# A change to a kernel

A Trainium2 kernel in Tile for eight cores. Each change is traced through the code before it is run; then its result is given, and at the end why.

## The inputs

From the reference program:

~~~python
kernel_name = 'mk_seq_postln_d1_jaxref_r8_36180f'
~~~

The reference program's inputs, by name, type and shape, before any split over the cores:

~~~text
L0_attn_x: bfloat16 [8, 1024, 128]
L0_attn_cos: bfloat16 [256, 128]
L0_attn_sin: bfloat16 [256, 128]
L0_attn_Wq: bfloat16 [128, 1024]
L0_attn_Wk: bfloat16 [128, 3072]
L0_attn_Wv: bfloat16 [128, 3072]
L0_attn_Wb: bfloat16 [128, 24]
L0_attn_Wa: bfloat16 [128, 8]
L0_attn_A_log: bfloat16 [8]
L0_attn_dt_bias: bfloat16 [8]
L0_attn_conv_q: bfloat16 [1024, 4]
L0_attn_conv_k: bfloat16 [3072, 4]
L0_attn_conv_v: bfloat16 [3072, 4]
L0_attn_Wg: bfloat16 [128, 1024]
L0_attn_rms_weight: bfloat16 [128]
L0_attn_Wo: bfloat16 [1024, 128]
L0_ffn_centroids: bfloat16 [8, 128]
L0_ffn_Wp: bfloat16 [128, 128]
L0_ffn_bp: bfloat16 [128]
L0_ffn_W1: bfloat16 [8, 128, 512]
L0_ffn_b1: bfloat16 [8, 512]
L0_ffn_W2: bfloat16 [8, 512, 128]
L0_ffn_b2: bfloat16 [8, 128]
~~~

## The kernel

This version passes the check below. Parts that the changes do not touch are left out, as marked.

~~~python
import numpy as np
import concourse.bass as bass
from concourse import mybir
AF = mybir.ActivationFunctionType
ALU = mybir.AluOpType
F32 = mybir.dt.float32
BF = mybir.dt.bfloat16
def input_shard_spec():
    return {"L0_attn_x": (("core_a", "core_b", "hbm"), None, None)}
class _Rec:
    def __init__(self):
        self.ops = None
        self.psum = []
    def wrap(self, eng, kind):
        rec = self
        class W:
            def __getattr__(_, name):
                f = getattr(eng, name)
                def call(*a, **k):
                    if rec.ops is None:
                        return f(*a, **k)
                    outs_ = [x for x in ([k["out"]] if "out" in k else [a[0]]) + [k.get("accum_out")] if x is not None]
                    ins_ = [x for x in list(a[0 if "out" in k else 1:]) + [v for n_, v in k.items() if n_ not in ("out", "accum_out")] if hasattr(x, "tensor")]
                    rec.ops.append((kind, _cost(kind, name, a, k), lambda: f(*a, **k), [x.tensor.name for x in outs_], [x.tensor.name for x in ins_]))
                return call
        return W()
def _n(ap):
    n = 1
    for d in ap.shape[1:]:
        n *= d
    return n
def _cost(kind, name, a, k):
# ... lines 33 to 36 left out
    if kind == "PE":
        f = 4 if a[1].dtype == F32 else 1
        return max(0.027, 0.003 + 0.000516 * n * f)
    if kind == "A":
        src = a[1]
        psum = src.dtype == F32
        extra = 0.093 if not isinstance(k.get("bias", 0.0), float) else 0.0
        return (0.051 if psum else 0.093) + 0.000833 * n + extra + (0.09 if "accum_out" in k else 0.0)
    if kind == "V":
        if name == "tensor_copy" and a[1].dtype == BF:
            return 0.067 + 0.00026 * n
        return 0.065 + 0.00104 * n
    if k.get("op") == ALU.pow:
        return 0.34 + 0.16 * n
    return 0.04 + (0.001 if name == "tensor_copy" else 0.0019) * n
def _masks():
# ... lines 53 to 56 left out
    P = {}
# ... lines 58 to 82 left out
def kernel(tc, ins, outs):
    nc = tc.nc
    REC = _Rec()
    V, A, G, PE, SY = (REC.wrap(e, k) for e, k in ((nc.vector, "V"), (nc.scalar, "A"), (nc.gpsimd, "G"), (nc.tensor, "PE"), (nc.sync, "SY")))
    out = outs[0]
    masks, moff = _masks()
    NM = masks.shape[1]
    mtab = nc.inline_tensor(masks)
    NS, NH = 8, 8
    KB, VB, QB = 0, 3072, 6144
    from contextlib import ExitStack
    with ExitStack() as es:
        P = lambda name, bufs, **k: es.enter_context(tc.sbuf_pool(name=name, bufs=bufs, **k))
        PS = lambda name, bufs: es.enter_context(tc.psum_pool(name=name, bufs=bufs))
# ... lines 97 to 103 left out
        def pst(pool, shape, name):
            if REC.ops is not None:
                t_ = pool.tile(shape, F32, name=name, tag="t")
                REC.psum.append((pool, t_[:].tensor.name))
                return t_
            return pool.tile(shape, F32, name=name, tag="t")
        cex = cst.tile([128, 3], F32, name="cex")
        for i_, v_ in enumerate((0.5, -0.5, -1.0)):
            V.memset(cex[:, i_:i_ + 1], v_)
        def powr(dst, src, ex):
            i_ = {0.5: 0, -0.5: 1, -1.0: 2}[ex]
            e_ = cex[0:src.shape[0], i_:i_ + 1]
            while len(e_.shape) < len(src.shape):
                e_ = e_.unsqueeze(len(e_.shape))
            G.tensor_tensor(dst, src, e_.to_broadcast(list(src.shape)), op=ALU.pow)
        def bc(ap, n):
            return ap.unsqueeze(len(ap.shape)).to_broadcast(list(ap.shape) + [n])
        WP = cst.tile([128, 4, 7168], BF, name="wp")
        Wba = cst.tile([128, 32], BF, name="wba")
        Wg = cst.tile([128, 1024], BF, name="wg")
        Wo = cst.tile([128, 8, 128], BF, name="wo")
        b2n = cst.tile([8, 128], BF, name="b2n")
        identt = cst.tile([128, 128], F32, name="identt")
        ident = identt[:]
        idb = cst.tile([128, 128], BF, name="idb")
        i32b = cst.tile([128, 32], BF, name="i32b")
        selb = cst.tile([128, 32], BF, name="selb")
        m32b = cst.tile([128, 32], BF, name="m32b")
        rowm = cst.tile([128, 2], F32, name="rowm")
        onesb = cst.tile([128, 128], BF, name="onesb")
        onesf = cst.tile([1, 128], F32, name="onesf")
        cmean = cst.tile([128, 1], BF, name="cmean")
        xT = cst.tile([128, 3 + 1024], BF, name="xT")
        sg2 = cst.tile([128, 8, 8, 4], F32, name="sg2")
        ea = cst.tile([128, 256], F32, name="ea")
        wR = cst.tile([128, 256], F32, name="wR")
        dec = cst.tile([128, 256], BF, name="dec")
        D8 = cst.tile([128, 256, 8], BF, name="D8")
        D3 = cst.tile([128, 256, 3], BF, name="D3")
        fB = cst.tile([128, 256], F32, name="fB")
        b1T = cst.tile([128, 32], F32, name="b1T")
        Wpf = cst.tile([128, 136], F32, name="wpf")
        bpf = cst.tile([1, 136], F32, name="bpf")
        cnb = cst.tile([128, 2, 8], F32, name="cnb")
        TTb = [cst.tile([128, 16, 128], BF, name=f"TT{i}") for i in range(1)]
        bd = cst.tile([128, 16, 128], BF, name="bd")
        T64b = [cst.tile([64, 16, 64], BF, name=f"T64{i}") for i in range(1)]
        VTb = [cst.tile([128, 4, 16, 4, 8], BF, name=f"VT{i}") for i in range(1)]
        srcs = {"k": ("L0_attn_Wk", "L0_attn_conv_k", KB), "v": ("L0_attn_Wv", "L0_attn_conv_v", VB), "q": ("L0_attn_Wq", "L0_attn_conv_q", QB)}
        kinds = (("k", 0), ("k", 1), ("k", 2), ("q", 0), ("v", 0), ("v", 1), ("v", 2))
        o2 = cst.tile([128, 8, 4, 4, 8], BF, name="o2")
        V.memset(o2[:, :, :, 0:3, :], 1.0)
        xin = ins["L0_attn_x"]
        with tc.sbuf_pool(name="st", bufs=1) as st, tc.sbuf_pool(name="st2", bufs=2) as st2, tc.sbuf_pool(name="wl", bufs=3) as wl:
            MK = st.tile([128, NM], F32, name="masks")
            SY.dma_start(out=MK[:], in_=mtab[:, :])
            m = lambda k: MK[:, moff[k][0]:moff[k][0] + moff[k][1]]
            xn = st.tile([128, 8, 128], BF, name="xn")
            SY.dma_start(out=xn[:], in_=xin[0].rearrange("(s p) d -> p s d", p=128))
            SY.dma_start(out=Wba[:, 0:24], in_=ins["L0_attn_Wb"][:, :])
            SY.dma_start(out=Wba[:, 24:32], in_=ins["L0_attn_Wa"][:, :])
            dtA = st.tile([128, 2, 8], BF, name="dta")
            SY.dma_start(out=dtA[:, 0, :], in_=ins["L0_attn_dt_bias"][:].partition_broadcast(128))
            SY.dma_start(out=dtA[:, 1, :], in_=ins["L0_attn_A_log"][:].partition_broadcast(128))
            for hg in range(2):
                for bi, (kd, n) in enumerate(kinds):
                    wn, cn, base = srcs[kd]
                    co = n * 1024 + hg * 512
                    wraw = wl.tile([128, 512], BF, name="wraw")
                    cb = wl.tile([128, 512, 4], BF, name="cb")
# ... lines 174 to 181 left out
            b1n = st.tile([32, 128], BF, name="b1n")
            SY.dma_start(out=b1n[:], in_=ins["L0_ffn_b1"][:, :].rearrange("e (k f) -> (e k) f", f=128))
            SY.dma_start(out=b2n[:], in_=ins["L0_ffn_b2"][:, :])
            rmsn = st.tile([1, 128], BF, name="rmsn")
            SY.dma_start(out=rmsn[:], in_=ins["L0_attn_rms_weight"][:].unsqueeze(0))
            cen = st.tile([8, 128], BF, name="cen")
            SY.dma_start(out=cen[:], in_=ins["L0_ffn_centroids"][:, :])
            Wpb = st.tile([128, 128], BF, name="wpb")
            SY.dma_start(out=Wpb[:], in_=ins["L0_ffn_Wp"][:, :])
            bpr = st.tile([1, 128], BF, name="bpr")
# ... lines 192 to 199 left out
            moffb = st.tile([128, 3], BF, name="moffb")
# ... lines 201 to 210 left out
            xrep = st.tile([128, 32, 4, 4, 8], BF, name="xrep")
# ... lines 212 to 220 left out
            zS = st.tile([128, 32, 32], F32, name="zS")
# ... lines 222 to 226 left out
            eb = st.tile([128, 32, 24], F32, name="eb")
            A.activation(eb[:], zS[:, :, 0:24], AF.Tanh, scale=0.5)
            V.tensor_scalar(eb[:], eb[:], 1.0, None, op0=ALU.add)
            ebv = eb[:].rearrange("p c (n h) -> p c n h", n=3)
            V.tensor_tensor(ebv, ebv, m("SELN").unsqueeze(1).unsqueeze(3).to_broadcast([128, 32, 3, 8]), op=ALU.mult)
            V.tensor_tensor(ebv[:, :, 0, :], ebv[:, :, 0, :], ebv[:, :, 1, :], op=ALU.add)
            for s in range(NS):
                V.tensor_tensor(sg2[:, s].rearrange("p h c -> p c h"), ebv[:, s * 4:s * 4 + 4, 0, :], ebv[:, s * 4:s * 4 + 4, 2, :], op=ALU.add)
            za = st.tile([128, 32, 8], F32, name="za")
            V.tensor_tensor(za[:], zS[:, :, 24:32], dtA[:, 0, :].unsqueeze(1).to_broadcast([128, 32, 8]), op=ALU.add)
            zb = st.tile([128, 32, 8], F32, name="zb")
            V.scalar_tensor_tensor(zb[:], za[:], -1.0, za[:], op0=ALU.mult, op1=ALU.max)
            A.activation(zb[:], zb[:], AF.Exp, scale=-1.0)
            eA = st.tile([128, 8], F32, name="eA")
            A.activation(eA[:], dtA[:, 1, :], AF.Exp)
            A.activation(zb[:], zb[:], AF.Ln, bias=1.0)
            V.tensor_scalar(za[:], za[:], 0.0, None, op0=ALU.max)
            V.tensor_tensor(za[:], za[:], zb[:], op=ALU.add)
            V.tensor_scalar(eA[:], eA[:], -1.0, None, op0=ALU.mult)
            V.tensor_tensor(za[:], za[:], eA[:].unsqueeze(1).to_broadcast([128, 32, 8]), op=ALU.mult)
            gg = st.tile([128, 8, 8, 4], F32, name="gg")
            for s in range(NS):
                V.tensor_scalar(gg[:, s].rearrange("p h c -> p c h"), za[:, s * 4:s * 4 + 4, :], -104.0, None, op0=ALU.max)
            ggf = gg[:].rearrange("p s h c -> p (s h c)")
            for (mn, dst) in (("LT", ea), ("LGq", wR), ("L1", dec), ("LB", fB)):
                pg = pst(ps_pre, [128, 256], "pg")
                PE.matmul(pg[:], m(mn), ggf, start=True, stop=True)
                A.activation(dst[:], pg[:], AF.Exp)
            V.tensor_scalar(wR[:], wR[:], rowm[:, 0:1], None, op0=ALU.mult)
            for q in range(4):
                r8 = st2.tile([128, 64, 8], F32, name="r8")
                V.tensor_tensor(r8[:], ggf[:, q * 64:q * 64 + 64].unsqueeze(2).to_broadcast([128, 64, 8]), m("R8").unsqueeze(1).to_broadcast([128, 64, 8]), op=ALU.mult)
                pg = pst(ps_pre, [128, 64, 8], "pg8")
                PE.matmul(pg[:].rearrange("p a b -> p (a b)"), m("LB"), r8[:].rearrange("p a b -> p (a b)"), start=True, stop=True)
                A.activation(D8[:, q * 64:q * 64 + 64, :], pg[:], AF.Exp)
            for q in range(2):
                r3 = st2.tile([128, 128, 3], F32, name="r3")
                V.tensor_tensor(r3[:], ggf[:, q * 128:q * 128 + 128].unsqueeze(2).to_broadcast([128, 128, 3]), m("R3").unsqueeze(1).to_broadcast([128, 128, 3]), op=ALU.mult)
                pg = pst(ps_pre, [128, 128, 3], "pg3")
                PE.matmul(pg[:].rearrange("p a b -> p (a b)"), m("LG"), r3[:].rearrange("p a b -> p (a b)"), start=True, stop=True)
                A.activation(D3[:, q * 128:q * 128 + 128, :], pg[:], AF.Exp)
                V.tensor_tensor(D3[:, q * 128:q * 128 + 128, :], D3[:, q * 128:q * 128 + 128, :], moffb[:].unsqueeze(1).to_broadcast([128, 128, 3]), op=ALU.mult)
            pb = pst(ps_post, [128, 32], "pb1")
            PE.matmul(pb[:], b1n[:], idb[0:32, 0:32], start=True, stop=True)
            V.tensor_copy(b1T[:], pb[:])
            pr = pst(ps_post, [128, 1], "prm")
            PE.matmul(pr[:], rmsn[:], onesb[0:1, 0:1], start=True, stop=True)
            rmsT = st.tile([128, 1], F32, name="rmsT")
            V.tensor_copy(rmsT[:], pr[:])
            V.tensor_scalar(Wo[:], Wo[:], rmsT[:, 0:1], None, op0=ALU.mult)
            cf = st.tile([8, 128], F32, name="cf")
            V.tensor_copy(cf[:], cen[:])
            cj = st.tile([8, 128], F32, name="cj")
            cn2 = st.tile([8, 4], F32, name="cn2")
            V.tensor_tensor(cj[:], cf[:], cf[:], op=ALU.mult)
            V.reduce_sum(cn2[:, 0:1], cj[:], axis=mybir.AxisListType.X)
            powr(cn2[:, 1:2], cn2[:, 0:1], 0.5)
            V.tensor_scalar(cn2[:, 1:2], cn2[:, 1:2], 1e-7, None, op0=ALU.max)
            V.reciprocal(cn2[:, 2:3], cn2[:, 1:2])
            V.tensor_scalar(cn2[:, 2:3], cn2[:, 2:3], 0.95, 1.0, op0=ALU.mult, op1=ALU.min)
            V.tensor_scalar(cf[:], cf[:], cn2[:, 2:3], None, op0=ALU.mult)
            V.tensor_tensor(cj[:], cf[:], cf[:], op=ALU.mult)
            V.reduce_sum(cn2[:, 3:4], cj[:], axis=mybir.AxisListType.X)
            V.tensor_scalar(cn2[:, 3:4], cn2[:, 3:4], 0.99, None, op0=ALU.min)
            V.tensor_copy(Wpf[:, 0:128], Wpb[:])
            pw = pst(ps_post, [128, 128], "pw")
            PE.matmul(pw[:], Wpf[:, 0:128], ident, start=True, stop=True)
            WpT = st.tile([128, 128], F32, name="wpT")
            V.tensor_copy(WpT[:], pw[:])
            pc = pst(ps_post, [128, 8], "pc")
            PE.matmul(pc[:], cf[:], ident[0:8, 0:8], start=True, stop=True)
            cT = st.tile([128, 8], F32, name="cT")
            V.tensor_copy(cT[:], pc[:])
            pwc = pst(ps_post, [128, 8], "pwc")
            PE.matmul(pwc[:], WpT[:], cT[:], start=True, stop=True)
            V.tensor_copy(Wpf[:, 128:136], pwc[:])
            V.tensor_copy(bpf[:, 0:128], bpr[:])
            pbp = pst(ps_post, [128, 1], "pbp")
            PE.matmul(pbp[:], bpf[:, 0:128], onesf[0:1, 0:1], start=True, stop=True)
            bpT = st.tile([128, 1], F32, name="bpT")
            V.tensor_copy(bpT[:], pbp[:])
            pbc = pst(ps_post, [1, 8], "pbc")
            PE.matmul(pbc[:], bpT[:], cT[:], start=True, stop=True)
            V.tensor_copy(bpf[:, 128:136], pbc[:])
            cdg = st.tile([8, 8], F32, name="cdg")
            V.tensor_scalar(cdg[:], ident[0:8, 0:8], cn2[:, 3:4], None, op0=ALU.mult)
            o8 = st.tile([8, 128], F32, name="o8")
            V.memset(o8[:], 1.0)
            pcn = pst(ps_post, [128, 8], "pcn")
            PE.matmul(pcn[:], o8[:], cdg[:], start=True, stop=True)
            V.tensor_copy(cnb[:, 0, :], pcn[:])
            V.tensor_scalar(cnb[:, 1, :], cnb[:, 0, :], -1.0, 1.0, op0=ALU.mult, op1=ALU.add)
        RW = dict(reuse_waits="tile")
        seg5 = P("seg5", 5, **RW)
        seg4 = P("seg4", 4, **RW)
        seg3 = P("seg3", 3, **RW)
        seg2 = P("seg2", 2, **RW)
        sm1 = P("sm1", 1, **RW)
        sm = P("sm", 2, **RW)
        S = []
        for hg in range(2):
            s0 = sm.tile([128, 4, 128], BF, name=f"S{hg}")
            V.memset(s0[:], 0.0)
            S.append(s0)
        def pipe(items):
            prev = None
            for mm, ev in items:
                t = mm()
                if prev is not None:
                    prev()
                yield
                prev = (lambda e, t_: lambda: e(t_))(ev, t)
            prev()
        def prework(s, hg, d):
            g0 = s * 32 + hg * 16
            tsl = s * 128
            XT = sm1.tile([128, 4, 16, 4, 8], BF, name="XT")
            qe = seg5.tile([128, 16], F32, name="qe")
            SG = seg5.tile([128, 4, 128], BF, name="SG")
            VT = VTb[0]
            d["qe"], d["SG"] = qe, SG
            XU = XT[:].rearrange("p h (c b) n t -> p (h c) (b n t)", b=4)
            VU = VT[:].rearrange("p h (c b) n t -> p (h c) (b n t)", b=4)
            AT = seg3.tile([128, 16, 96], BF, name="AT")
            d["AT"] = AT
            DE = sm1.tile([128, 16, 4, 8], BF, name="DE")
            X2 = [AT[:].rearrange("p a b -> p (a b)")[:, q * 512:q * 512 + 512].rearrange("p (a b) -> p a b", a=4) for q in range(3)]
            X2.append(DE[:].rearrange("p u n t -> p (u n t)").rearrange("p (a b) -> p a b", a=4))
            XR = seg3.tile([128, 16, 128], BF, name="XR")
            VR = seg3.tile([128, 16, 128], BF, name="VR")
            d["XR"], d["VR"] = XR, VR
            items = []
            def proj(ki, kd, n):
                def mm():
                    pp = pst(ps_a, [128, 4, 128], "pp")
                    base = srcs[kd][2] + n * 1024 + hg * 512
                    for hh in range(4):
                        for i in range(4):
                            PE.matmul(pp[:, hh, :], WP[:, i, base + hh * 128:base + hh * 128 + 128], xT[:, tsl + i:tsl + i + 128], start=i == 0, stop=i == 3)
                    return pp
                def ev(pp):
                    dst, nn = VT if kd == "v" else XT, 3 if kd == "q" else n
                    A.activation(dst[:, :, :, nn, :], pp[:].rearrange("p h (a t) -> p h a t", t=8), AF.Silu)
                    if ki >= 4:
                        A.activation(X2[ki - 4], XU[:, (ki - 4) * 4:(ki - 4) * 4 + 4, :], AF.Square)
                return mm, ev
            def gmm():
                pp = pst(ps_a, [128, 4, 128], "pp")
                for hh in range(4):
                    h = hg * 4 + hh
                    PE.matmul(pp[:, hh, :], Wg[:, h * 128:h * 128 + 128], xT[:, tsl + 3:tsl + 131], start=True, stop=True)
                return pp
            def gev(pp):
                A.activation(SG[:], pp[:], AF.Silu)
                A.activation(X2[3], XU[:, 12:16, :], AF.Square)
            items = [proj(ki, kd, n) for ki, (kd, n) in enumerate(kinds)] + [(gmm, gev)]
            yield from pipe(items)
            d["silu"] = True
            def krf(q):
                def mm():
                    pk = pst(ps_a, [128, 4, 128], "pk")
                    for j in range(4):
                        PE.matmul(pk[:, j, :], XU[:, q * 4 + j, :], idb[:], start=True, stop=True)
                    return pk
                def ev(pk):
                    A.activation(XR[:, q * 4:q * 4 + 4, :], pk[:], AF.Copy)
                return mm, ev
            def vrf(q):
                def mm():
                    pv = pst(ps_a, [128, 4, 128], "pv")
                    for j in range(4):
                        PE.matmul(pv[:, j, :], VU[:, q * 4 + j, :], idb[:], start=True, stop=True)
                    return pv
                def ev(pv):
                    V.tensor_tensor(VR[:, q * 4:q * 4 + 4, :], pv[:], bc(bR[:, q * 4:q * 4 + 4], 128), op=ALU.mult)
                return mm, ev
            def atf(q):
                def mm():
                    pg = pst(ps_a, [128, 4, 96], "pgo")
                    for j in range(4):
                        u = q * 4 + j
                        PE.matmul(pg[:, j, :], XU[:, u, :], XU[:, u, 32:128], start=True, stop=True)
                    return pg
                def ev(pg):
                    V.tensor_tensor(
                        AT[:, q * 4:q * 4 + 4, :].rearrange("p u (b m) -> p (u b) m", b=3),
                        pg[:].rearrange("p u (b m) -> p (u b) m", b=3),
                        bc(D3[:, g0 + q * 4:g0 + q * 4 + 4, :].rearrange("p u b -> p (u b)"), 32), op=ALU.mult)
                return mm, ev
            rr = sm.tile([128, 16], F32, name="rr")
            bR = sm.tile([128, 16], F32, name="bR")
            sN = sm.tile([128, 16], F32, name="sN")
            sF = seg3.tile([128, 16], F32, name="sF")
            aS = seg3.tile([128, 16], BF, name="aS")
            d["sF"], d["aS"] = sF, aS
            def nmm():
                pn = pst(ps_a, [128, 16], "pn")
                for u in range(16):
                    PE.matmul(pn[:, u:u + 1], X2[u // 4][:, u % 4, :], onesb[:, 0:1], start=True, stop=True)
                return pn
            def nev(pn):
                V.tensor_scalar(rr[:], pn[:], 1e-6, None, op0=ALU.add)
                V.tensor_scalar(qe[:], rr[:], 1.28e-3, None, op0=ALU.mult)
                powr(rr[:], rr[:], -0.5)
            yield from pipe([krf(0), (nmm, nev), krf(1), krf(2), atf(0), krf(3), atf(1), atf(2), atf(3)])
            yield 3.0
            V.tensor_tensor(bR[:], rr[:], sg2[:, s, hg * 4:hg * 4 + 4].rearrange("p h c -> p (h c)"), op=ALU.mult)
            V.tensor_tensor(sN[:], rr[:], bR[:], op=ALU.mult)
            V.tensor_scalar(sN[:], sN[:], -1.0, rowm[:, 1:2], op0=ALU.mult, op1=ALU.add)
            V.tensor_tensor(sF[:], sN[:], fB[:, g0:g0 + 16], op=ALU.mult)
            V.tensor_tensor(aS[:], sN[:], ea[:, g0:g0 + 16], op=ALU.mult)
            sD8 = sm1.tile([128, 16, 8], BF, name="sD8")
            G.tensor_tensor(sD8[:], D8[:, g0:g0 + 16, :], bc(sN[:], 8), op=ALU.mult)
            G.tensor_tensor(DE[:], sD8[:].unsqueeze(2).to_broadcast([128, 16, 4, 8]), m32b[:].rearrange("p (n t) -> p n t", n=4).unsqueeze(1).to_broadcast([128, 16, 4, 8]), op=ALU.mult)
            cur = seg2.tile([128, 16, 2, 32], BF, name="EP")
            d["E"] = cur
            def emm():
                pg = pst(ps_a, [128, 16, 32], "pgd")
                for u in range(16):
                    for b in range(4):
                        PE.matmul(pg[32 * b:32 * b + 32, u, :], XU[:, u, 32 * b:32 * b + 32], XU[:, u, 32 * b:32 * b + 32], start=True, stop=True)
                return pg
            def eev(pg):
                V.tensor_tensor(cur[:, :, 0, :], pg[:], DE[:].rearrange("p u n t -> p u (n t)"), op=ALU.mult)
                V.tensor_tensor(cur[:, :, 1, :], cur[:, :, 0, :], i32b[:].unsqueeze(1).to_broadcast([128, 16, 32]), op=ALU.add)
            yield from pipe([vrf(0), vrf(1), vrf(2), vrf(3), (emm, eev)])
        def invert(d):
            cur = d["E"]
            def tobd(src):
                ET = sm1.tile([128, 16, 32], BF, name="ET")
                V.transpose(ET[:], src)
                for b in (3, 0, 1, 2):
                    sl = slice(32 * b, 32 * b + 32)
                    (G if b == 3 else V).tensor_copy(bd[sl, :, sl], ET[sl, :, :])
            def hop(src, dst, extra):
                def item(q):
                    us = slice(q * 8, q * 8 + 8)
                    def mm():
                        pe = pst(ps_a, [128, 8, 2, 32], "pe2")
                        for j in range(8):
                            u = q * 8 + j
                            PE.matmul(pe[:, j, :, :].rearrange("p a b -> p (a b)"), bd[:, u, :], src[:, u, :, :].rearrange("p a b -> p (a b)"), start=True, stop=False)
                            PE.matmul(pe[:, j, 1, :], idb[:], extra(u), start=False, stop=True)
                        return pe
                    def ev(pe):
                        A.activation(dst[:, us, :, :], pe[:], AF.Copy)
                    return mm, ev
                yield from pipe([item(0), item(1)])
                yield
            def hop1(src, dst, extra):
                pe = pst(ps_inv, [128, 16, 32], "pe1")
                for u in range(16):
                    PE.matmul(pe[:, u, :], bd[:, u, :], src[:, u, :], start=True, stop=extra is None)
                    if extra is not None:
                        PE.matmul(pe[:, u, :], idb[:], extra(u), start=False, stop=True)
                yield
                A.activation(dst, pe[:], AF.Copy)
                yield
            T1 = sm.tile([128, 16, 2, 32], BF, name="EQ")
            T2 = sm.tile([128, 16, 2, 32], BF, name="EQ")
            TC = seg2.tile([128, 16, 32], BF, name="TC")
            tobd(cur[:, :, 0, :])
            yield
            yield from hop(cur, T1, lambda u: i32b[:])
            yield from hop1(T1[:, :, 0, :], T1[:, :, 0, :], None)
            tobd(T1[:, :, 0, :])
            yield
            yield from hop(T1, T2, lambda u: T1[:, u, 1, :])
            yield from hop(T2, T2, lambda u: T1[:, u, 1, :])
            tobd(T2[:, :, 0, :])
            yield
            yield from hop1(T2[:, :, 1, :], T2[:, :, 0, :], lambda u: T2[:, u, 1, :])
            yield from hop1(T2[:, :, 0, :], TC[:], lambda u: T2[:, u, 1, :])
            TTc = seg2.tile([128, 16, 32], BF, name="TTc")
            V.transpose(TTc[:], TC[:])
            d["TC"], d["TTc"] = TC, TTc
        def mergefold(s, hg, d):
# ... lines 504 to 506 left out
            KRw = seg2.tile([128, 16, 128], BF, name="KRw")
            UV = seg2.tile([128, 16, 128], BF, name="UV")
            Am = seg2.tile([128, 16, 128], BF, name="Am")
            Hq = seg2.tile([128, 16, 32], BF, name="Hq")
            d["KRw"], d["UV"], d["Am"], d["Hq"] = KRw, UV, Am, Hq
            def krw(q):
                us = slice(q * 4, q * 4 + 4)
                G.tensor_tensor(KRw[:, us, :], XR[:, us, :], bc(wR[:, g0 + q * 4:g0 + q * 4 + 4], 128), op=ALU.mult)
            YA = sm1.tile([128, 16, 32], BF, name="YA")
# ... lines 516 to 547 left out
            YB = sm1.tile([128, 16, 64], BF, name="YB")
            def yb(q):
                us = slice(q * 8, q * 8 + 8)
                def mm():
                    py = pst(ps_a, [128, 8, 64], "pyb")
                    for j in range(8):
                        u = q * 8 + j
                        PE.matmul(py[64:128, j, :], AT[0:64, u, 32:96], T64[:, u, :], start=True, stop=True)
                    return py
                def ev(py):
                    V.tensor_tensor(YB[64:128, us, :], py[64:128], bc(sF[64:128, us], 64), op=ALU.mult)
                return mm, ev
            def zb(q):
                us = slice(q * 8, q * 8 + 8)
                def mm():
                    pz = pst(ps_a, [128, 8, 64], "pzb")
                    for j in range(8):
                        u = q * 8 + j
                        PE.matmul(pz[0:64, j, :], YB[64:128, u, :], TT[64:128, u, 64:128], start=True, stop=True)
                    return pz
                def ev(pz):
                    A.activation(TT[0:64, us, 64:128], pz[0:64], AF.Copy)
                return mm, ev
            yield from pipe([yb(0), yb(1)])
            yield
            XRa, Hr, Dg = {}, {}, {}
            def xra(q):
                us = slice(q * 4, q * 4 + 4)
                XRa[q] = sm.tile([128, 4, 128], BF, name="XRa")
                V.tensor_tensor(XRa[q][:], XR[:, us, :], bc(aS[:, us], 128), op=ALU.mult)
            def dgf(q):
                Dg[q] = sm.tile([128, 4, 128], BF, name="Dg")
                G.tensor_tensor(Dg[q][:], idb[:].unsqueeze(1).to_broadcast([128, 4, 128]), bc(dec[:, g0 + q * 4:g0 + q * 4 + 4], 128), op=ALU.mult)
            xra(0)
            dgf(0)
            yield from pipe([zb(0), zb(1)])
            yield
            def hit(q):
                def mm():
                    pH = pst(ps_a, [128, 4, 128], "pH")
                    for j in range(4):
                        PE.matmul(pH[:, j, :], TT[:, q * 4 + j, :], XRa[q][:, j, :], start=True, stop=True)
                    if q < 3:
                        krw(q + 1)
                    return pH
                def ev(pH):
                    Hr[q] = sm.tile([128, 4, 128], BF, name="Hr")
                    A.activation(Hr[q][:], pH[:], AF.Copy)
                return mm, ev
            def uit(q):
                us = slice(q * 4, q * 4 + 4)
                def mm():
                    pU = pst(ps_a, [128, 4, 128], "pU")
                    for j in range(4):
                        PE.matmul(pU[:, j, :], TT[:, q * 4 + j, :], VR[:, q * 4 + j, :], start=True, stop=True)
                    pq = pst(ps_a, [128, 4, 32], "pq")
                    for j in range(4):
                        PE.matmul(pq[:, j, :], XRa[q][:, j, :], TT[:, q * 4 + j, :].rearrange("p (b n t) -> p b n t", b=4, n=4)[:, :, 3, :], start=True, stop=True)
                    if q < 3:
                        xra(q + 1)
                    return pU, pq
                def ev(t):
                    pU, pq = t
                    A.activation(UV[:, us, :], pU[:], AF.Copy)
                    V.tensor_copy(Hq[:, us, :], pq[:])
                return mm, ev
            def ait(q):
                def mm():
                    pA = pst(ps_a, [128, 4, 128], "pA")
                    for j in range(4):
                        PE.matmul(pA[:, j, :], Hr[q][:, j, :], KRw[:, q * 4 + j, :], start=True, stop=True)
                    if q < 3:
                        dgf(q + 1)
                    return pA
                def ev(pA):
                    V.tensor_tensor(Am[:, q * 4:q * 4 + 4, :], pA[:], Dg[q][:], op=ALU.add)
                return mm, ev
            yield from pipe([hit(0), uit(0), hit(1), ait(0), uit(1), hit(2), ait(1), uit(2), hit(3), ait(2), uit(3), ait(3)])
        def chain(s, hg, d):
            KRw, UV, Am, Hq = d["KRw"], d["UV"], d["Am"], d["Hq"]
            po = pst(ps_po, [128, 4, 128], "po")
            d["po"] = po
            for c in range(4):
# ... lines 631 to 640 left out
                Sn = sm.tile([128, 4, 128], BF, name=f"S{hg}")
# ... lines 642 to 644 left out
        XS = {}
        ogs = [None]
        def post_h(s, hg, d):
            if hg == 0:
                ogs[0] = sm1.tile([128, 8, 128], BF, name="og")
            og = ogs[0]
            po = d["po"]
            ogu = sm1.tile([128, 4, 128], BF, name="ogu")
            V.tensor_tensor(ogu[:], po[:], d["SG"][:], op=ALU.mult)
            pm = pst(ps_post, [128, 16], "pm")
            for hf in range(2):
                A.activation(o2[:, :, :, 3, :], po[:, hf * 2:hf * 2 + 2, :].rearrange("p h (c b t) -> p (h c) b t", c=4, b=4), AF.Square)
                yield
                for u in range(8):
                    PE.matmul(pm[:, hf * 8 + u:hf * 8 + u + 1], o2[:, u].rearrange("p b n t -> p (b n t)"), cmean[:, 0:1], start=True, stop=True)
                yield
                if hf == 1:
                    d["pofree"] = True
            rs = sm1.tile([128, 16], F32, name="rs")
            V.tensor_tensor(rs[:], pm[:], d["qe"][:], op=ALU.add)
            powr(rs[:], rs[:], -0.5)
            sls = sm1.tile([128, 16, 32], BF, name="sls")
            G.tensor_tensor(sls[:], selb[:].unsqueeze(1).to_broadcast([128, 16, 32]), bc(rs[:], 32), op=ALU.mult)
            yield
            pr = pst(ps_post, [128, 512], "prs")
            PE.matmul(pr[:], onesb[:], sls[:].rearrange("p u t -> p (u t)"), start=True, stop=True)
            yield
            V.tensor_tensor(og[:, hg * 4:hg * 4 + 4, :], pr[:].rearrange("p (h t) -> p h t", h=4), ogu[:], op=ALU.mult)
        def post(s):
            og = ogs[0]
            xr = sm.tile([128, 128], BF, name="xr")
            SY.dma_start(out=xr[:], in_=xin[0, s * 128:s * 128 + 128, :])
            pw_ = pst(ps_post, [128, 128], "pwo")
            for h in range(8):
                PE.matmul(pw_[:], og[:, h, :], Wo[:, h, :], start=h == 0, stop=h == 7)
            yield
            y = sm1.tile([128, 128], F32, name="y")
            V.tensor_tensor(y[:], pw_[:], xr[:], op=ALU.add)
            X = dict(x1=sm.tile([128, 128], F32, name="x1"), T=sm.tile([128, 128], BF, name="x1T"), comb=sm.tile([128, 8], F32, name="comb"))
            XS[s] = X
            x1 = X["x1"][:]
            yield from lnorm(x1, y[:])
            yield
            pt = pst(ps_post, [128, 128], "px1")
            PE.matmul(pt[:], x1, ident, start=True, stop=True)
            yield
            xf = sm1.tile([128, 128], F32, name="xf")
            V.tensor_copy(xf[:], pt[:])
            A.activation(X["T"][:], pt[:], AF.Copy)
            yield
            pr_ = pst(ps_post, [128, 136], "prt")
            PE.matmul(pr_[:], onesf[:], bpf[:], start=True, stop=False)
            PE.matmul(pr_[:], xf[:], Wpf[:], start=False, stop=True)
            yield
            yield from router(pr_, X["comb"][:])
            yield
            pct = pst(ps_post, [8, 128], "pct")
            PE.matmul(pct[:], X["comb"][:], ident, start=True, stop=True)
            yield
            cbT = sm.tile([8, 128], BF, name="cbT")
            V.tensor_copy(cbT[:], pct[:])
            yield
            pb2 = pst(ps_post, [128, 128], "pb2")
            PE.matmul(pb2[:], cbT[:], b2n[:], start=True, stop=True)
            yield
            V.tensor_tensor(x1, x1, pb2[:], op=ALU.add)
        def lnorm(dst, src):
            st = sm.tile([128, 6], F32, name="st")
            mv = sm.tile([128, 2], F32, name="mv")
            V.bn_stats(st[:], src)
            V.bn_aggr(mv[:], st[:])
            V.tensor_scalar(mv[:, 1:2], mv[:, 1:2], 1e-5, None, op0=ALU.add)
            powr(mv[:, 1:2], mv[:, 1:2], -0.5)
            yield
            V.tensor_scalar(dst, src, mv[:, 0:1], mv[:, 1:2], op0=ALU.subtract, op1=ALU.mult)
        def router(pr_, comb):
            t = sm.tile([128, 8], F32, name="rt")
            j = sm1.tile([128, 128], BF, name="rj")
            A.activation(j[:], pr_[:, 0:128], AF.Square, accum_out=t[:, 0:1])
            yield
            powr(t[:, 1:2], t[:, 0:1], 0.5)
            yield
            V.tensor_scalar(t[:, 1:2], t[:, 1:2], 1e-7, None, op0=ALU.max)
            V.reciprocal(t[:, 2:3], t[:, 1:2])
            V.tensor_scalar(t[:, 2:3], t[:, 2:3], 0.95, 1.0, op0=ALU.mult, op1=ALU.min)
            V.tensor_tensor(t[:, 3:4], t[:, 2:3], t[:, 2:3], op=ALU.mult)
            V.tensor_scalar(t[:, 3:4], t[:, 3:4], t[:, 0:1], 0.99, op0=ALU.mult, op1=ALU.min)
            V.tensor_scalar(t[:, 4:5], t[:, 2:3], -2.0, None, op0=ALU.mult)
            V.tensor_scalar(t[:, 5:6], t[:, 3:4], -1.0, 1.0, op0=ALU.mult, op1=ALU.add)
            a = sm.tile([128, 8], F32, name="ra")
            V.scalar_tensor_tensor(a[:], pr_[:, 128:136], t[:, 4:5], cnb[:, 0, :], op0=ALU.mult, op1=ALU.add)
            V.tensor_scalar(a[:], a[:], t[:, 3:4], 0.0, op0=ALU.add, op1=ALU.max)
            dn = sm.tile([128, 8], F32, name="rd")
            V.tensor_scalar(dn[:], cnb[:, 1, :], t[:, 5:6], 1e-7, op0=ALU.mult, op1=ALU.add)
            V.reciprocal(dn[:], dn[:])
            V.scalar_tensor_tensor(a[:], a[:], 2.0, dn[:], op0=ALU.mult, op1=ALU.mult)
            V.tensor_scalar(a[:], a[:], 1.1920929e-07, None, op0=ALU.max)
            V.tensor_scalar(dn[:], a[:], 2.0, None, op0=ALU.add)
            V.tensor_tensor(dn[:], dn[:], a[:], op=ALU.mult)
            powr(dn[:], dn[:], 0.5)
            yield
            V.tensor_scalar(dn[:], dn[:], 1.0, None, op0=ALU.add)
            V.tensor_tensor(a[:], a[:], dn[:], op=ALU.add)
            V.reciprocal(a[:], a[:])
            mx = sm.tile([128, 8], F32, name="rmx")
            V.max(mx[:], a[:])
            V.reciprocal(t[:, 6:7], mx[:, 0:1])
            V.tensor_scalar(dn[:], a[:], mx[:, 1:2], None, op0=ALU.is_ge)
            V.scalar_tensor_tensor(a[:], a[:], t[:, 6:7], dn[:], op0=ALU.mult, op1=ALU.mult)
            V.reduce_sum(t[:, 7:8], a[:], axis=mybir.AxisListType.X)
            V.reciprocal(t[:, 7:8], t[:, 7:8])
            V.tensor_scalar(comb, a[:], t[:, 7:8], None, op0=ALU.mult)
        def ffn(s):
            X = XS[s]
            acc, xTt, comb = X["x1"], X["T"], X["comb"]
            W = {}
            def load(e):
                w1e = sm.tile([128, 512], BF, name="w1e")
                SY.dma_start(out=w1e[:], in_=ins["L0_ffn_W1"][e, :, :])
                w2e = sm.tile([128, 4, 128], BF, name="w2e")
                SY.dma_start(out=w2e[:], in_=ins["L0_ffn_W2"][e, :, :].rearrange("(k f) d -> f k d", f=128))
                W[e] = (w1e, w2e)
            load(0)
            load(1)
            yield 2.5
            hT = {}
            def up(e):
                def mm():
                    ph = pst(ps_a, [128, 4, 128], "ph")
                    for k in range(4):
                        PE.matmul(ph[:, k, :], W[e][0][:, k * 128:k * 128 + 128], xTt[:], start=True, stop=True)
                    return ph
                def ev(ph):
                    hT[e] = sm.tile([128, 4, 128], BF, name="hT")
                    for k in range(4):
                        A.activation(hT[e][:, k, :], ph[:, k, :], AF.Gelu, bias=b1T[:, e * 4 + k:e * 4 + k + 1])
                return mm, ev
            def down(e):
                def mm():
                    py = pst(ps_post, [128, 128], "py")
                    for k in range(4):
                        PE.matmul(py[:], hT[e][:, k, :], W[e][1][:, k, :], start=k == 0, stop=k == 3)
                    if e + 2 < 8:
                        load(e + 2)
                    return py
                def ev(py):
                    V.scalar_tensor_tensor(acc[:], py[:], comb[:, e:e + 1], acc[:], op0=ALU.mult, op1=ALU.add)
                return mm, ev
            its = [up(0), up(1)]
            for e in range(8):
                its.append(down(e))
                if e + 2 < 8:
                    its.append(up(e + 2))
            yield from pipe(its)
        def outp(s):
            ob = sm.tile([128, 128], BF, name="ob")
            yield from lnorm(ob[:], XS[s]["x1"][:])
            ev = sm1.tile([128, 8, 128], BF, name="ev")
            yield
            def coll():
                with tc.collective(replica_groups=[list(range(8))], shared_outs=[ev[:]], sems=1) as cc:
                    (recv,) = cc.sems
                    cc.remote_dma_broadcast_einops(ev[:], ob[:], remote_sem=recv, repeat="R p f -> S p R f")
                    cc.wait_inc(recv, 16, acquire=[ev[:]])
            REC.ops.append(("G", 1.0, coll, [ev[:].tensor.name], [ob[:].tensor.name]))
            yield 4.0
            SY.dma_start(out=out[:, s * 128:s * 128 + 128, :].rearrange("r p f -> p r f"), in_=ev[:])
        def seq(*gs):
            for g in gs:
                yield from g
        D = [dict() for _ in range(16)]
        done = {}
        active = []
        def ok(*names):
            return all(n in done or n[1] < 0 for n in names)
        def silu_busy():
            return any(t["n"][0] == "ph1" and not D[t["n"][1]].get("silu") for t in active)
        stages = {
            "chain": (16, lambda p: chain(p // 2, p % 2, D[p]), lambda p: ok(("mf", p), ("chain", p - 1)) and (p == 0 or D[p - 1].get("pofree"))),
            "mf": (16, lambda p: mergefold(p // 2, p % 2, D[p]), lambda p: ok(("inv", p), ("mf", p - 1), ("chain", p - 2))),
            "inv": (16, lambda p: invert(D[p]), lambda p: ok(("ph1", p), ("inv", p - 1), ("mf", p - 2))),
            "ph1": (16, lambda p: prework(p // 2, p % 2, D[p]), lambda p: ok(("ph1", p - 1), ("mf", p - 3), ("posth", p - 5), ("inv", p - 2)) and not any(t["n"][0] == "ffn" for t in active)),
            "posth": (16, lambda p: post_h(p // 2, p % 2, D[p]), lambda p: ok(("chain", p), ("posth", p - 1), ("post", p // 2 - 1))),
            "post": (8, lambda q: post(q), lambda q: ok(("posth", 2 * q + 1), ("post", q - 1), ("ffn", q - 2), ("outp", q - 2))),
            "ffn": (8, lambda q: ffn(q), lambda q: ok(("post", q), ("ffn", q - 1)) and not silu_busy()),
            "outp": (8, lambda q: outp(q), lambda q: ok(("ffn", q), ("outp", q - 1))),
        }
        prio = dict(ph1=4, ffn=1, chain=2, posth=2, mf=2, inv=2, post=3, outp=3)
        Q = 0.6
        nxt = {k: 0 for k in stages}
        fe = {k: 0.0 for k in ("PE", "A", "V", "G", "SY")}
        LAT = {"PE": 0.27, "A": 0.2, "V": 0.17, "G": 0.2, "SY": 2.2}
        nbank = {id(ps_a): 5, id(ps_post): 1, id(ps_ch): 1, id(ps_po): 1}
        freeb = {k: [0.0] * n for k, n in nbank.items()}
        bank_of, wr, rd, reads_left = {}, {}, {}, {}
        single = {x[:].tensor.name for x in (bd, TTb[0], T64b[0], VTb[0], o2)}
        nlog = []
        def peek(t):
            while not t["ops"] and not t["end"]:
                REC.ops, REC.psum = [], []
                try:
                    next(t["g"])
                except StopIteration:
                    t["end"] = True
                for p_, n_ in REC.psum:
                    bank_of[n_] = id(p_)
                for o_ in REC.ops:
                    for n_ in o_[4]:
                        if n_ in bank_of:
                            reads_left[n_] = reads_left.get(n_, 0) + 1
                t["ops"] = REC.ops
                REC.ops, REC.psum = None, []
        def start_of(t):
            e_, c_, th, ws, rs_ = t["ops"][0]
            b = fe[e_]
            for n_ in rs_:
                lat_, w_ = wr.get(n_, ("", 0.0))
                b = max(b, w_ if lat_ == e_ else w_ + LAT.get(lat_, 0.0))
            for n_ in ws:
                if n_ in single:
                    b = max(b, rd.get(n_, 0.0))
                if n_ in bank_of and n_ not in wr:
                    if not freeb[bank_of[n_]]:
                        return None
                    b = max(b, min(freeb[bank_of[n_]]))
            return b
        engs = {mybir.EngineType.PE, mybir.EngineType.Activation, mybir.EngineType.DVE, mybir.EngineType.Pool}
        with tc.manual_schedule(engines=engs):
            while True:
                for k, (cnt, mk, can) in stages.items():
                    if nxt[k] < cnt and not any(t["n"][0] == k for t in active) and can(nxt[k]):
                        t = dict(n=(k, nxt[k]), g=mk(nxt[k]), ops=[], end=False)
                        nxt[k] += 1
                        active.append(t)
                        peek(t)
                if not active:
                    break
                cand = [(int(st_ / Q), prio[t["n"][0]], st_, i_) for i_, t in enumerate(active) if t["ops"] for st_ in [start_of(t)] if st_ is not None]
                if cand:
                    _, _, st_, i_ = min(cand)
                    t = active[i_]
                    e_, c_, th, ws, rs_ = t["ops"].pop(0)
                    fe[e_] = st_ + c_
                    for n_ in ws:
                        if n_ in bank_of and n_ not in wr:
                            freeb[bank_of[n_]].remove(min(freeb[bank_of[n_]]))
                        wr[n_] = (e_, fe[e_])
                    for n_ in rs_:
                        rd[n_] = max(rd.get(n_, 0.0), fe[e_] + (0.1 if e_ != "SY" else 2.2))
                        if n_ in bank_of:
                            reads_left[n_] -= 1
                            if reads_left[n_] == 0:
                                freeb[bank_of[n_]].append(fe[e_] + 0.1)
                    th()
                    nlog.append((t["n"], st_, e_, c_))
                    peek(t)
                for t in [t for t in active if t["end"] and not t["ops"]]:
                    done[t["n"]] = max(fe.values())
                    active.remove(t)
        import collections
        b=collections.Counter(); st={}; en={}
        for n,s0,e,c in nlog:
            b[e]+=c; st.setdefault(n,s0); en[n]=max(en.get(n,0),s0+c)
        print("MODEL",fe,dict(b))
        for n in sorted(st,key=lambda n:st[n]):
            if n[1] in (5,6) or (n[0] in('ffn','post','outp') and n[1]==2): print(n,round(st[n],1),round(en[n],1),round(en[n]-st[n],1))
~~~

## The check

Each version is built for the chip and then run in the instruction-level simulator with its race detector on. The run must end, and the outputs must be finite and agree with the reference within bounds. A version can fail by a data race, a semaphore race, a deadlock, NaN or inf, wrong values, a read of memory that it has not written, or a refusal by the build. The simulator fills memory that was never written with NaN and refuses most reads of bytes that still belong to an earlier tile. Tile gives a tile its slot at its first write; tiles of one tag take their slots in the order in which the code first writes them, while other ready work may be reordered; a deadlock over slots is found when the kernel is built.

## Change 1, to the kernel above

~~~diff
--- before.py
+++ after.py
@@ -829,8 +829,7 @@
             "ffn": (8, lambda q: ffn(q), lambda q: ok(("post", q), ("ffn", q - 1)) and not silu_busy()),
             "outp": (8, lambda q: outp(q), lambda q: ok(("ffn", q), ("outp", q - 1))),
         }
-        prio = dict(ph1=4, ffn=1, chain=2, posth=2, mf=2, inv=2, post=3, outp=3)
-        Q = 0.6
+        bias = dict(chain=0, posth=0, mf=0, inv=0, post=0, ffn=0, outp=0, ph1=0)
         nxt = {k: 0 for k in stages}
         fe = {k: 0.0 for k in ("PE", "A", "V", "G", "SY")}
         LAT = {"PE": 0.27, "A": 0.2, "V": 0.17, "G": 0.2, "SY": 2.2}
@@ -879,9 +878,9 @@
                         peek(t)
                 if not active:
                     break
-                cand = [(int(st_ / Q), prio[t["n"][0]], st_, i_) for i_, t in enumerate(active) if t["ops"] for st_ in [start_of(t)] if st_ is not None]
+                cand = [(st_ - bias[t["n"][0]], i_, st_) for i_, t in enumerate(active) if t["ops"] for st_ in [start_of(t)] if st_ is not None]
                 if cand:
-                    _, _, st_, i_ = min(cand)
+                    _, i_, st_ = min(cand)
                     t = active[i_]
                     e_, c_, th, ws, rs_ = t["ops"].pop(0)
                     fe[e_] = st_ + c_
@@ -901,10 +900,3 @@
                 for t in [t for t in active if t["end"] and not t["ops"]]:
                     done[t["n"]] = max(fe.values())
                     active.remove(t)
-        import collections
-        b=collections.Counter(); st={}; en={}
-        for n,s0,e,c in nlog:
-            b[e]+=c; st.setdefault(n,s0); en[n]=max(en.get(n,0),s0+c)
-        print("MODEL",fe,dict(b))
-        for n in sorted(st,key=lambda n:st[n]):
-            if n[1] in (5,6) or (n[0] in('ffn','post','outp') and n[1]==2): print(n,round(st[n],1),round(en[n],1),round(en[n]-st[n],1))
~~~

### Trace

1. The diff, hunk by hunk.
 - Hunk 1 drops `prio` and `Q = 0.6` and adds `bias`, a dict with 0 for each of eight stage names. No buffer, bank or tag is touched.
 - Hunk 2 alters the candidate tuple from `(int(st_ / Q), prio, st_, i_)` to `(st_ - bias, i_, st_)`, and its unpacking. This decides the order in which recorded instructions are emitted, hence the queue order of every engine in `engs` and the order of first writes in every shared tag and PSUM pool.
 - Hunk 3 drops the printed summary built from `nlog`.

2. Names. `bias` holds chain, posth, mf, inv, post, ffn, outp and ph1, the eight keys of `stages`, so `bias[t["n"][0]]` never misses. `prio` and `Q` have no other printed reader. The new tuple has three fields and `_, i_, st_ = min(cand)` takes fields 2 and 3 as index and start, so `t = active[i_]` is right. Index is unique per tuple, so `min` always has a total order. Hunk 3 removes `collections`, local `b`, `st` and `en`, all used after the context only; no instruction was in it.

3. Does the new order break order inside one stage? `t["ops"].pop(0)` takes a stage's instructions in recorded order, and `peek` runs the generator only when its list is empty. With two stages at starts 10.1 and 10.5, the old key put both in bucket 16 or 17 and let `prio` choose; the new one picks 10.1. Within prework, `pipe` still gives mm(0); mm(1), ev(0); and so on to the last ev. Data order within a stage is unchanged.

4. Order between stages. Data passes through `D[p]`, `XS`, `ogs` and the state tiles. `chain` needs `("mf", p)` and `("chain", p - 1)`; `mf` needs `("inv", p)`; `inv` needs `("ph1", p)`; `posth` needs `("chain", p)`. At p=0 the absent names have negative index and pass. At p=7: `inv` waits for mf 5, `ph1` for mf 4, posth 2 and inv 5. At p=15 the same form holds. `done` is set only when a stage has ended and its list is empty, so every producer is emitted before its consumer whatever the key. Tile derives semaphores from the emitted accesses, so reordered reads of a written tile stay ordered.

5. Do the single buffers survive? `bd` is touched only by `invert`, `VTb[0]` by `prework`, `o2` by `post_h`, `TTb` and `T64b` by the merge stage as printed. One instance of a kind runs at a time (`any(t["n"][0] == k ...)`). No two stages interleave on them.

6. Shared tags in SBUF. `lnorm` is called by both `post` and `outp`, with `st` and `mv` in `sm`, two slots. Could a third instance be first written while two are still unread? post q+1 needs post q, and outp q needs ffn q, which needs post q. So at most one post and one outp are alive together, two tiles for two slots. `x1` has two slots: post 2 waits for `("outp", 0)`, the last reader of x1 of 0. `qe` and `SG` have five slots: ph1 5 waits for posth 0. `XR` has three: ph1 3 waits for mf 0. `EP` has two: ph1 2 waits for inv 0. These are gates, not timing.

7. PSUM pool `ps_a`, five banks in `nbank`. Could all stages starve so that `cand` is empty for ever? Held-while-asking: prework 1, invert 1, ffn 1, and mergefold 2 when `uit` asks for `pq` after holding the bank of the item before it and `pU`. That sums to 5, so a state exists with every stage at `return None`; the loop would then spin. It needs ph1 (past its silu part), inv, mf and ffn each caught at that point with no consumer poppable. An ev comes after the next mm in the list, so it cannot rescue. The gates do not exclude it; the old key did not either. Only numerical starts decide, and `_cost` is partly left out.

8. PSUM pool `ps_post`, one bank in the model. `reads_left` is counted per chunk. In `router` the Square reads `pr_` in one chunk; at its pop the count goes 1 to 0 and the bank is appended. The later `V.scalar_tensor_tensor(a[:], pr_[:, 128:136], ...)` counts 0 to 1 to 0 and appends again. After post 0 the list therefore carries a surplus entry, and the model may place `py` of ffn between the two halves of `pm` in post_h. Then PE would hold `py` behind a slot whose last writers stand later on PE: a slot deadlock found at build.

9. When can that meet? posth 2q+2 may run beside ffn q, since its gate asks post q but not ffn q. posth and post themselves exclude each other: post q needs posth 2q+1, posth 2q+2 needs post q. So only ffn against posth or post q+1 matters. The exposed window in post_h is the second Square, about 0.05 + 0.2 plus latencies of 0.1 and 0.2, under 1 µs per posth, and in router about 1.5 µs. ffn is barred while silu work is active and ph1 is barred while ffn is active, so ffn runs just after post q, while the next posth still needs mf and chain of its p. The old key gave ffn rank 1 against 2 and 3, which made it more eager to step into these windows; the new one lets the earlier start go first. The exposure persists but is not evidently enlarged.

10. `po` likewise is read in several chunks, so `ps_po` also gains entries. Here `D[p - 1].get("pofree")` gates the next chain until the last Square has been recorded and the chunk before emitted; that closes the interleaving independent of the model. The chain's own banks and `ps_inv` lie in left-out lines.

11. Bank conflicts and accumulation. Each `pst` tile is bank-padded in its own slot; the accumulating groups `pp`, `pe2`, `prt` and `pwo` are emitted inside one stage on PE, and another stage's matmul goes to another live tile, hence another bank. The Trainium skill puts `first_mm` clearing at a 2 KiB bank, so foreign groups are not cleared. Per-slice groups within one bank stay sequential as before.

12. Weighing. Values, reads and operands are unaffected: the change only permutes legal emission. The riskiest access is `py` in `ps_post` beside `pm` or `prt`, and the five-bank starvation of `ps_a`; both are possible on some order, neither shown to occur. Data order is closed by the `ok(...)` gates of `stages`. A pass is the likelier forecast, with deadlock as the one real alternative.

Verdict before the run: it passes the check (chance of passing: 63 in 100).

### Result

The version deadlocked.

~~~text
concourse.bass_interp.DeadlockException: Deadlock detected!
Tile xr_9191 (needed by I-9193, InstDMACopy from kernel.py::24) is waiting for a slot of tag 'xr' (without tag= or offset=, a tile's tag is its name) of pool 'sm' (bufs=2); all of that tag's slots are held by xr_5451, xr_7275.
Tile w2e_5158 (needed by I-5169, InstDMACopy from kernel.py::24) is waiting for a slot of tag 'w2e' (without tag= or offset=, a tile's tag is its name) of pool 'sm' (bufs=2); all of that tag's slots are held by w2e_4969, w2e_5101.
Tile py_5156 (needed by I-5162, InstMatmult from kernel.py::24) is waiting for a slot of tag 't' of pool 'pspost' (bufs=1); all of that tag's slots are held by pm_5018.
Tile w1e_5292 (needed by I-5301, InstDMACopy from kernel.py::24) is waiting for a slot of tag 'w1e' (without tag= or offset=, a tile's tag is its name) of pool 'sm' (bufs=2); all of that tag's slots are held by w1e_5157, w1e_5239.
If the tiles on a line above must be live at the same time, raise bufs= for their tag or give some of them another tag.
Core 0, ins I-5163, InstMatmult from kernel.py::24 deadlocked waiting for instruction I-5162, InstMatmult from kernel.py::24 to start in instruction I-5163
Core 0, ins I-5165, InstMatmult from kernel.py::24 deadlocked waiting for instruction I-5163, InstMatmult from kernel.py::24 to start in instruction I-5165
Core 0, ins I-5178, InstMatmult from kernel.py::24 deadlocked waiting for instruction I-5177, InstMatmult from concourse/kernels/
~~~

## Trying a fix

Step 8 found it: `py_5156` (I-5162) waits on `pspost` for `pm_5018`; the `xr`, `w1e` and `w2e` lines are likely consequences. Hunk 2 exposed router's double release. Both `pr_` reads need one chunk; `down(7)` also asks before `down(6)` is evacuated, so it leaned on that surplus.

~~~diff
--- before.py
+++ after.py
@@ -722,4 +722,6 @@
             j = sm1.tile([128, 128], BF, name="rj")
             A.activation(j[:], pr_[:, 0:128], AF.Square, accum_out=t[:, 0:1])
+            a = sm.tile([128, 8], F32, name="ra")
+            V.tensor_copy(a[:], pr_[:, 128:136])
             yield
             powr(t[:, 1:2], t[:, 0:1], 0.5)
@@ -732,6 +734,5 @@
             V.tensor_scalar(t[:, 4:5], t[:, 2:3], -2.0, None, op0=ALU.mult)
             V.tensor_scalar(t[:, 5:6], t[:, 3:4], -1.0, 1.0, op0=ALU.mult, op1=ALU.add)
-            a = sm.tile([128, 8], F32, name="ra")
-            V.scalar_tensor_tensor(a[:], pr_[:, 128:136], t[:, 4:5], cnb[:, 0, :], op0=ALU.mult, op1=ALU.add)
+            V.scalar_tensor_tensor(a[:], a[:], t[:, 4:5], cnb[:, 0, :], op0=ALU.mult, op1=ALU.add)
             V.tensor_scalar(a[:], a[:], t[:, 3:4], 0.0, op0=ALU.add, op1=ALU.max)
             dn = sm.tile([128, 8], F32, name="rd")
@@ -796,5 +797,6 @@
                 if e + 2 < 8:
                     its.append(up(e + 2))
-            yield from pipe(its)
+            yield from pipe(its[:-1])
+            yield from pipe(its[-1:])
         def outp(s):
             ob = sm.tile([128, 128], BF, name="ob")
~~~

Every printed `ps_post` tile now releases its one modelled bank once, after its last read, so `py` cannot enter between the halves of `pm`. Splitting the last `pipe` item records `ev(6)` before `mm(7)`, which the exact count requires. The fp32 copy reuses `ra` and changes no value or space total. The shifted order may still starve the five `ps_a` banks, or expose left-out `ps_ch` accounting; both look less likely than a pass. Chance of passing: 77 in 100.

The patched version passed the check.

The run confirms that single release and the tail split together pass the check; no run tested either hunk alone, and the patched version was not run on a chip. The patch cures the fault for the check and keeps the new candidate key. `router` gains one Vector copy. `po` is still returned more than once; only the `pofree` gate covers it, so it is another place to mend.

## Why change 1 failed

The rule, from the message and the code: a modelled bank must be handed back once for each tile, after its last read, unless a gate keeps the next tile out. A surplus return stays in the list after its own tile is gone, so here the one from `prt` let `py` in while `pm` held the only slot. Another stage's first write can then precede accesses to the older tile on the PE queue, whose emitted order `manual_schedule` keeps. The first passing kernel has the same double return; only the emission order that `Q` and `prio` gave avoided the collision.

On a chip. The build stops while the instructions are being ordered, so no program exists and nothing reaches a chip.

The trace in hindsight. Step 8 found the cause exactly; step 9 talked it away and step 12 called it "neither shown to occur". Step 12's "only permutes legal emission" is false, since the new emission order breaks the slot order. Step 9 assumed that "ffn runs just after post q, while the next posth still needs mf and chain". The gates say otherwise: chain 2 needs mf 2, chain 1 and `D[1]`'s `pofree`, none of which waits for post 0. So chain 2 may already be done when post 0 ends, and posth 2 and ffn 0 both open on `("post", 0)`.

Its window "under 1 µs" was not checked either. `start_of` begins from `fe["A"]`, so the second Square can queue behind ffn's own Gelu work, which widens the gap between the halves of `pm`.

The old `prio` was read only as making ffn eager; the order it gave, with `Q`, was the sole protection, and the change replaced it. Step 7 saw that an ev comes after the next mm, but did not apply this to `down(6)` and `down(7)` on the one `ps_post` bank.

Step 3 is also wrong: 10.1/0.6 and 10.5/0.6 fall in buckets 16 and 17, not in one. Step 10 dates `pofree` too early: `peek` reaches that line only after the last Square and its eight matmuls have been emitted, so its conclusion stands on a stronger gate than it states. Step 11's list of accumulating groups leaves out `py` and `pe1`; both are also emitted inside one stage, so its conclusion holds. The `ps_a` starvation of step 7 is not ruled out by the printed gates of the patched version; its build did finish, so it did not occur in that order.

To carry over. When a change reorders emission under a hand-kept bank model, check that each PSUM tile is returned once even when its reads fall in several recorded chunks. A surplus return that no gate covers should be weighed as a live slot deadlock where the stages can hold more tiles at once than the pool has slots. Before removing a surplus, check whether some request only succeeded because of it.
